# A change to a kernel

A Trainium2 kernel in raw Bass. Each change is traced through the code before it is run; then its result is given, and at the end why.

## The inputs

From the reference program:

~~~python
kernel_name = 'mk_decoder_postln_d1_seqx_r4_542f23'
~~~

The reference program's inputs, by name, type and shape:

~~~text
x: float32 [8, 512, 256]
ctx_1024: float32 [8, 512, 256]
L0_attn_Wqkv: float32 [256, 768]
L0_attn_Wout: float32 [256, 256]
L0_xattn_w_q: float32 [256, 256]
L0_xattn_b_q: float32 [256]
L0_xattn_w_k: float32 [256, 256]
L0_xattn_b_k: float32 [256]
L0_xattn_w_v: float32 [256, 256]
L0_xattn_b_v: float32 [256]
L0_xattn_w_o: float32 [256, 256]
L0_xattn_b_o: float32 [256]
L0_ffn_gate_w: float32 [8, 256]
L0_ffn_we_gate: float32 [8, 256, 256]
L0_ffn_we_up: float32 [8, 256, 256]
L0_ffn_we_down: float32 [8, 256, 256]
L0_ffn_ws_gate: float32 [512, 256]
L0_ffn_ws_up: float32 [512, 256]
L0_ffn_ws_down: float32 [256, 512]
~~~

## The kernel

This version passes the check below. Parts that the changes do not touch are left out, as marked.

~~~python
import concourse.bass as bass
from concourse import mybir
from contextlib import ExitStack
from dataclasses import dataclass, field
import numpy as np
F32 = mybir.dt.float32
F32R = mybir.dt.float32r
ALU = mybir.AluOpType
ACT = mybir.ActivationFunctionType
AX = mybir.AxisListType
P = 128
B, T, D = 8, 512, 256
# ... lines 13 to 18 left out
NSC, RING = 3, 4
SKIP_AT, SKIP = 13, 2
LEAD = 7
# ... lines 22 to 24 left out
STEPS = NG * TT
# ... lines 26 to 41 left out
        12: [("ln1", 1, -3), ("xt", 0, -1)], 13: [("nm1", 0, -2)], 14: [("xt", 1, -1)], 15: [("q", 0, 1)],
    },
    SECOND: {
        0: [("qf", 0, 1), ("k", 0, 1)], 1: [("nm1", 1, -2), ("ot0", 0, 0)], 2: [("kf", 0, 1), ("ot0", 1, 0), ("q", 1, 1)],
        3: [("ot0", 2, 0), ("k", 1, 1)], 4: [("qf", 1, 1), ("ot0", 3, 0)], 5: [("nm1", 2, -2), ("kf", 1, 1), ("v", 0, 1)],
        6: [("nt0", 0, 0), ("x1b", 0, -1)], 7: [("nt0", 1, 0)], 8: [("w0", 0, 0)], 9: [("nm1", 3, -2), ("w0", 1, 0)],
        10: [("v", 1, 1), ("ln0", 0, 0)], 11: [("ln0", 1, 0)], 12: [("c", 0, -1)], 13: [("nm0", 0, 1)], 15: [("cq", 0, -1)],
    },
}
S0 = {
    0: [("qf", 0, 1), ("k", 0, 1)], 1: [("nm0", 1, 0)], 2: [("kf", 0, 1), ("q", 1, 1)], 3: [("k", 1, 1)], 4: [("qf", 1, 1)],
    5: [("nm0", 2, 0), ("kf", 1, 1), ("v", 0, 1)], 9: [("nm0", 3, 0)], 10: [("v", 1, 1)], 11: [("x", 0, 2)], 13: [("nm0", 0, 1)],
    15: [("q", 0, 2)],
}
S1 = {
    0: [("qf", 0, 2), ("k", 0, 2)], 1: [("nm0", 1, 1), ("ot0", 0, 0)], 2: [("kf", 0, 2), ("ot0", 1, 0), ("q", 1, 2)],
    3: [("ot0", 2, 0), ("k", 1, 2)], 4: [("qf", 1, 2), ("ot0", 3, 0)], 5: [("nm0", 2, 1), ("kf", 1, 2), ("v", 0, 2)],
    6: [("nt0", 0, 0)], 7: [("nt0", 1, 0)], 8: [("w0", 0, 0)], 9: [("nm0", 3, 1), ("w0", 1, 0)], 10: [("v", 1, 2), ("ln0", 0, 0)],
    11: [("ln0", 1, 0)], 12: [("c", 0, 0), ("xt", 0, 0)], 13: [("nm0", 0, 2)], 14: [("xt", 1, 0)], 15: [("cq", 0, 0)],
}
S2 = {
    0: [("ck", 0, 0)], 1: [("nm0", 1, 2), ("ot0", 0, 1)], 2: [("ot0", 1, 1), ("cq", 1, 0)],
    3: [("ot0", 2, 1), ("ck", 1, 0)], 4: [("ot0", 3, 1), ("cv", 0, 0)], 5: [("nm0", 2, 2), ("cv", 1, 0)], 6: [("nt0", 0, 1), ("x1b", 0, 0)],
    7: [("nt0", 1, 1)], 8: [("w0", 0, 1)], 9: [("nm0", 3, 2), ("w0", 1, 1)], 10: [("ln0", 0, 1)], 11: [("ln0", 1, 1), ("x", 0, 3)],
    12: [("xt", 0, 1)], 13: [("nm1", 0, 0)], 14: [("xt", 1, 1)], 15: [("q", 0, 3)],
}
S7 = {11: [("ln1", 0, -3), ("c", 0, -1)], 15: [("cq", 0, -1)]}
C5 = {
    0: [("ck", 0, 6)], 1: [("nm1", 1, 5), ("ot0", 0, 7)], 2: [("ot0", 1, 7), ("cq", 1, 6)],
    3: [("ot0", 2, 7), ("ck", 1, 6)], 4: [("ot0", 3, 7), ("cv", 0, 6)], 5: [("nm1", 2, 5), ("cv", 1, 6)], 6: [("nt0", 0, 7), ("x1b", 0, 6)],
    7: [("nt0", 1, 7)], 8: [("w0", 0, 7)], 9: [("nm1", 3, 5), ("w0", 1, 7)], 10: [("ln0", 0, 7)], 11: [("ln0", 1, 7), ("c", 0, 7)],
    12: [("xt", 0, 7)], 13: [("nm1", 0, 6)], 14: [("xt", 1, 7)], 15: [("cq", 0, 7)],
}
C6 = {
    0: [("ck", 0, 7)], 1: [("nm1", 1, 6), ("ot1", 0, 5)], 2: [("ot1", 1, 5), ("cq", 1, 7)],
    3: [("ot1", 2, 5), ("ck", 1, 7)], 4: [("ot1", 3, 5), ("cv", 0, 7)], 5: [("nm1", 2, 6), ("cv", 1, 7)], 7: [("nt1", 0, 5)],
    8: [("nt1", 1, 5)], 9: [("nm1", 3, 6), ("w1", 0, 5)], 10: [("w1", 1, 5)], 11: [("ln1", 0, 5)], 12: [("ln1", 1, 5)],
    13: [("nm1", 0, 7)], 14: [("x1b", 0, 7)],
}
AHEAD = 3
GATE = B + 3
C7 = {
    0: [("c", 0, B)], 1: [("nm1", 1, 7), ("ot1", 0, 6)], 2: [("ot1", 1, 6)], 3: [("ot1", 2, 6)], 4: [("ot1", 3, 6), ("c", 0, B + 1)],
    5: [("nm1", 2, 7)], 6: [("nt1", 0, 6)], 7: [("nt1", 1, 6)], 8: [("w1", 0, 6), ("c", 0, B + 2)],
    9: [("nm1", 3, 7), ("w1", 1, 6), ("c", 0, B + 3)], 10: [("xt", 0, B), ("ln1", 0, 6)], 11: [("xt", 1, B), ("ln1", 1, 6)], 12: [("xt", 0, B + 1)],
    13: [("xt", 1, B + 1)], 14: [("xt", 0, B + 2), ("x1b", 0, 8)], 15: [("xt", 1, B + 2)],
}
PER = {"q": 2, "k": 2, "v": 2, "ck": 2, "cv": 2, "xt": 2, "cq": 2, "nt0": 2, "nt1": 2, "w0": 2, "w1": 2,
       "ot0": TT, "ot1": TT, "nm0": NG, "nm1": NG, "x": 1, "c": 1}
AFTER_ACT = ("ck", "cq", "xt", "nt0", "nt1")
SPLIT = ("q", "k", "ck", "cq", "xt", "nt0", "nt1", "nm0", "nm1", "x", "c")
def exists(b):
    return not isinstance(b, int) or 0 <= b < B
def shifted(table, k):
    return {s: [(kind, n, k + off) for kind, n, off in table[s] if exists(k + off)] for s in table}
@dataclass
class Half:
    name: str
    table: dict
    before: object
    cur: tuple = None
    nxt: tuple = None
    prv: tuple = None
    older: tuple = None
    tail: tuple = None
    k: object = None
    loads: dict = field(default_factory=dict)
    own: dict = field(default_factory=dict)
    cross: dict = field(default_factory=dict)
    stacks: dict = field(default_factory=dict)
    result: dict = field(default_factory=dict)
    clear: object = None
    def behind(self, s):
        if s:
            return [(*t, self.slots) for t in self.table.get(s - 1, [])]
        return [(*t, self.before.slots) for t in self.before.table.get(STEPS - 1, [])] if self.before else []
    def maxima(self, s):
        if s >= STEPS - LEAD:
            inst, first = self.nxt, TT * (s - (STEPS - LEAD))
        else:
# ... lines 122 to 128 stand in the diff
                users += [None] * SKIP
            for j in range(HG):
                if turn:
                    users.append(("max", *turn[j]))
                users += [t for t in self.table.get(s, []) if is_job(t[0]) and j == job_at(t[0])]
        return users
    def owners(self):
        last = self.before.owners() if self.before else [None] * RING
        for i, user in enumerate(self.ring_users(), self.base):
            last[i % RING] = user or last[i % RING]
        return last
    @property
    def base(self):
        if self.name in ("first", "second") or not self.before:
            return 0
        return (self.before.base + len(self.before.ring_users())) % RING
    @property
    def slots(self):
        return {u[0:2] if u[0] != "max" else ("max", u[1][0], u[2]): i % RING
                for i, u in enumerate(self.ring_users(), self.base) if u}
def is_job(kind):
    return kind in PER and kind not in ("x", "c")
def job_at(kind):
    return NM_AT if kind in ("nm0", "nm1") else JOB_AT
BANK_AT = {(SELF, 0): 1, (SELF, 1): 2, (CROSS, B - 2): 2, (CROSS, B - 1): 0}
def score_bank(inst, n):
    at = inst[0] if not isinstance(inst[1], int) else BANK_AT.get(inst, inst[0])
    return (n + at) % NSC
def previous(inst):
    a, b = inst
    if a == SELF:
        before = (CROSS, b - 3) if exists(b - 3) else (SELF, b - 1)
    else:
        before = (SELF, b + LAG) if exists(b + LAG) else (CROSS, b - 1)
    return alive(before)
def values_room(inst):
    return 2 if isinstance(inst[1], int) and inst in ((SELF, 1), (CROSS, B - 2)) else inst[0]
def alive(inst):
    return inst if exists(inst[1]) else None
def stacks_of(cur, nxt, prv):
    return {0: (cur, prv, 3), 4: (nxt, cur, 0), 8: (nxt, cur, 1), 12: (nxt, cur, 2)}
def first(k, before=None):
    cur, nxt, prv = alive((SELF, k)), alive((CROSS, k - 2)), alive((CROSS, k - 3))
    return Half("first", shifted(TASKS[FIRST], k), before, cur, nxt, prv, alive((SELF, k - 1)), prv,
                k=k, loads={2: [("x", k + 1), ("xin", k)]}, cross={1: (k - 2, 0), 6: (k - 2, 1)},
                stacks=stacks_of(cur, nxt, prv), result={14: k - 3}, clear=k)
def second(k, before=None):
    cur, nxt, prv = alive((CROSS, k - 2)), alive((SELF, k + 1)), alive((SELF, k))
    return Half("second", shifted(TASKS[SECOND], k), before, cur, nxt, prv, alive((CROSS, k - 3)), prv,
                k=k, loads={2: [("c", k - 1)]}, own={3: (k + 1, 0), 7: (k + 1, 1)}, stacks=stacks_of(cur, nxt, prv))
def before_loop():
    lead = first(-1)
    lead.loads, lead.clear = {}, None
    own = second(-1, lead)
    own.loads = {8: [("x", 1)]}
    own.table = {**own.table, 11: [("x", 0, 1)], 15: [("q", 0, 1)]}
    s0, s1, s2, c0 = (SELF, 0), (SELF, 1), (SELF, 2), (CROSS, 0)
    own0 = Half("own0", S0, own, s0, s1, None, None, None, loads={2: [("xin", 0), ("x", 2)]}, own={3: (1, 0), 7: (1, 1)},
                stacks=stacks_of(s0, s1, None), clear=0)
    own1 = Half("own1", S1, own0, s1, s2, s0, None, s0, loads={2: [("c", 0)], 11: [("xin", 1)]}, own={3: (2, 0), 7: (2, 1)},
                stacks=stacks_of(s1, s2, s0), clear=1)
    own2 = Half("own2", S2, own1, s2, c0, s1, s0, s1, loads={2: [("x", 3)], 11: [("xin", 2)]}, cross={1: (0, 0), 6: (0, 1)},
                stacks=stacks_of(s2, c0, s1), clear=2)
    out = second(2, own2)
    out.older = s1
    return [lead, own, own0, own1, own2, out]
def behind_loop():
    s7, c4, c5, c6, c7 = (SELF, B - 1), (CROSS, B - 4), (CROSS, B - 3), (CROSS, B - 2), (CROSS, B - 1)
    seventh = first(B - 1, second(B - 2))
    seventh.table = {**seventh.table, **shifted(S7, B - 1)}
    seventh.loads[2].append(("c", B - 2))
    fifth = Half("cross5", C5, seventh, c5, c6, s7, c4, s7, loads={2: [("c", B - 1)]}, cross={1: (B - 2, 0), 6: (B - 2, 1)},
                 stacks=stacks_of(c5, c6, s7))
    sixth = Half("cross6", C6, fifth, c6, c7, c5, s7, c5, loads={9: [("ahead", 0)], 12: [("ahead", 1), ("ahead", 2)]},
                 cross={1: (B - 1, 0), 6: (B - 1, 1)},
                 stacks=stacks_of(c6, c7, c5), result={14: B - 3})
    last = Half("cross7", C7, sixth, c7, None, c6, c5, c6, loads={0: [("ahead", 3)]}, stacks={0: (c7, c6, 3)}, result={14: B - 2})
    post = Half("post", shifted(TASKS[FIRST], B + 2), last, None, None, c7, c6, c7, result={14: B - 1})
    return [seventh, fifth, sixth, last, post]
def upto(kind, b, n):
# ... lines 209 to 215 left out
def attention_phase(nc, x, xT, cT, w_att, tables, b_cols, bo_rows, x2, hbm_self, hbm_cross, slots_x, sums,
# ... lines 217 to 221 left out
    with ExitStack() as ctx:
# ... lines 223 to 262 left out
        ps_ring = ctx.enter_context(nc.psum_tensor("ps_ring", [P, RING, T], F32))
# ... lines 264 to 284 left out
        def every_period(eng, half):
            for h in before_loop():
                half(h)
            for k in range(3, B - 1):
                half(first(k, second(k - 1)))
                half(second(k, first(k)))
# ... lines 291 to 667 left out
        def _(dve):
# ... lines 669 to 776 left out
            def half(h):
                slots = h.slots
                for s in range(STEPS):
                    turn = h.maxima(s)
# ... lines 781 to 786 left out
                    for kind, n, b, of in behind:
                        if kind not in ("nm0", "nm1") and not (turn and kind in AFTER_ACT):
                            task(kind, n, b, of.get((kind, n)))
                    for j in range(HG):
                        if j == 1 and turn:
# ... lines 792 to 798 left out
                        if turn:
                            inst, n = turn[j]
# ... lines 801 to 805 left out
        def _(pe):
# ... lines 807 to 835 left out
            def turn(n, slot, src):
                for t in range(TT):
                    ins = nc.tensor.transpose(bank(slot)[:, P * t:P * t + P], src[:, t, P * n:P * n + P], ident[:, :])
                return ins
            def job(kind, n, b, slot):
# ... lines 841 to 855 left out
                elif kind in ("nt0", "nt1"):
                    a = kind[2]
                    pe.wait_ge(read[f"ot{a}"], upto(f"ot{a}", b, TT - 1))
                    ins = turn(n, slot, on)
# ... lines 860 to 863 left out
                elif kind == "xt" and is_ahead(b):
                    pe.wait_ge(in_sem["xin"], (b + 1) * 16)
                    ins = turn(n, slot, rows_ahead(b - B))
                elif kind == "xt":
                    pe.wait_ge(ln_done[SELF], b * TT + TT)
                    ins = turn(n, slot, x1)
# ... lines 870 to 929 left out
            def half(h):
# ... lines 931 to 934 left out
                owners, slots = (h.before.owners() if h.before else [None] * RING), h.slots
# ... lines 936 to 940 left out
                for s in range(STEPS):
                    turn = h.maxima(s)
                    for j in range(HG):
# ... lines 944 to 950 left out
                        if turn:
                            inst, n = turn[j]
# ... lines 953 to 970 left out
I = 256
# ... lines 972 to 1018 left out
    step(v.tensor_reduce(mx, logits, axis=AX.X, op=ALU.max))
    v.tensor_tensor(shifted, logits, wide(mx), ALU.subtract).then_inc(shift_done, 1)
    eng.wait_ge(rexp_done, i + 1)
    step(v.tensor_reduce(total_e, e, axis=AX.X, op=ALU.add))
    step(v.reciprocal(inv, total_e))
    step(v.tensor_tensor(s, e, wide(inv), ALU.mult))
    step(v.tensor_reduce(top1, s, axis=AX.X, op=ALU.max))
    step(v.tensor_tensor(eq, s, wide(top1), ALU.is_equal))
    step(v.tensor_tensor(cand, eq, number, ALU.mult))
    step(v.tensor_reduce(j1, cand, axis=AX.X, op=ALU.min))
    step(v.tensor_tensor(one, number, wide(j1), ALU.is_equal))
    step(v.scalar_tensor_tensor(out=rest, in0=one, scalar=-2.0, in1=s, op0=ALU.mult, op1=ALU.add))
    step(v.tensor_reduce(top2, rest, axis=AX.X, op=ALU.max))
    step(v.tensor_tensor(eq, rest, wide(top2), ALU.is_equal))
    step(v.tensor_tensor(cand, eq, number, ALU.mult))
    step(v.tensor_reduce(j2, cand, axis=AX.X, op=ALU.min))
# ... lines 1035 to 1037 left out
def moe_phase(nc, x2, slots_x, sums, w_moe, out, x2_out, rooms, banks, held, made):
    with ExitStack() as ctx:
# ... lines 1040 to 1050 left out
        before = sb("before", [P, P], BF16)
# ... lines 1052 to 1104 left out
        def by_pairs(eng, count, body, unit=1):
# ... lines 1106 to 1109 left out
            if count > 4 * unit:
                with eng.Fori(1, count // (2 * unit) - 1) as k:
                    pair(k)
            pair(count // (2 * unit) - 1)
# ... lines 1114 to 1601 left out
            moments(B - 2)
            last_moments()
        @block.tensor
        def _(pe):
            def products(o, pairs):
                parts = ((HI, HI), (HI, LO), (LO, HI))
                for n, (l, r) in enumerate(pairs):
                    for k, (a, b) in enumerate(parts):
                        ins = nc.tensor.matmul(o, l(a), r(b), start=(n == 0 and k == 0),
                                               stop=(n == len(pairs) - 1 and k == len(parts) - 1))
                return ins
            def turn(i, f):
                if f == 0:
                    pe.wait_ge(x_in[i % HELD], 16 * (i // HELD + 1))
                after(pe, xlo_done, (i - AHEAD) * FC + f)
                for t in range(TT):
                    ins = nc.tensor.transpose(ps_t[:, 0, P * t:P * t + P], xin[:, i % HELD, t, P * f:P * f + P],
                                              ident[:, :])
                ins.then_inc(xt_done, 1)
            def count(i):
                pe.wait_ge(step_done, i * ROUTE_STEPS + SELECTED)
                nc.tensor.matmul(counts[:, :, :], before[:, :], sel[:, :, :], start=True, stop=False)
                for d in range(1, TT + 1):
                    ins = nc.tensor.matmul(counts[:, d:, :], ones[:, :], sel[:, 0:TT + 1 - d, :], start=False,
                                           stop=(d == TT))
                ins.then_inc(cnt_done, 1)
            def gate_or_up(j, c, kind):
                i, n = JOBS[j]
                read = h_done if kind else silu_done
                if j == LATE:
                    pe.wait_ge(read, of_chunk(CHUNKS - 2 + c))
                elif j:
                    pe.wait_ge(read, of_job(j - 1, c))
                products(ps_gu[:, 2 * c + kind, :],
                         [(lambda a, f=f: weights[n][:, a, kind, f, P * c:P * c + P], lambda b, f=f: xf[:, i, b, f, :])
                          for f in range(FC)]).then_inc(gu_done, 1)
            def gate_up(j, c):
                for kind in range(2):
                    gate_or_up(j, c, kind)
            def down_pair(j, pair):
                i, n = JOBS[j]
                if pair == 0:
                    pe.wait_ge(hlo_done, of_job(j, IC - 1))
                if j == LATE:
                    pe.wait_ge(ym_done, out_of_chunk(CHUNKS - 2 + pair, CT - 1))
                elif j:
                    pe.wait_ge(ym_done, out_of_job(j - 1, pair))
                for half in range(2):
                    t = P * (2 * pair + half)
                    ins = products(ps_dn[:, pair, D * half:D * half + D],
                                   [(lambda a, c=c: hf[:, j % 2, a, c, t:t + P], lambda b, c=c: weights[n][:, b, 2, c, :])
                                    for c in range(IC)])
                ins.then_inc(dn_done, 1)
            def down(j):
                for pair in range(2):
                    down_pair(j, pair)
            def score(i):
                after(pe, xlo_done, (i - AHEAD) * FC + FC)
                products(ps_t[0:NE, 0, :], [(lambda a, f=f: wg[:, a, f, :], lambda b, f=f: xf[:, i, b, f, :])
                                            for f in range(FC)]).then_inc(products_done, 1)
            def turn_logits(i):
                pe.wait_ge(kept_done, i + 1)
                after(pe, ready, i + 2)
                for t in range(TT):
                    ins = nc.tensor.transpose(logits[:, t, :], by_expert[:, P * t:P * t + P], ident[0:NE, 0:NE])
                ins.then_inc(logits_done, 1)
            def turn_ahead(i):
                pe.wait_ge(kept_done, i)
                turn(i, 0)
            score(1)
            gate_or_up(1, 0, 0)
            pe.wait_ge(consts, 7)
            pe.wait_ge(w_lo, 1)
            count(0)
            gate_or_up(1, 0, 1)
            gate_or_up(1, 1, 0)
            turn_logits(1)
            gate_or_up(1, 1, 1)
            score(2)
            down(0)
            turn_ahead(AHEAD)
            count(1)
            turn_logits(2)
            for i in range(2, B):
                gate_up(i, 0)
                if i + 1 < B:
                    turn(i + 1, 1)
                gate_or_up(i, 1, 0)
                count(i)
                gate_or_up(i, 1, 1)
                if i + 1 < B:
                    score(i + 1)
                down_pair(i - 1, 0)
                if i + 2 < B:
                    turn_ahead(i + 2)
                if i + 1 < B:
                    turn_logits(i + 1)
                down_pair(i - 1, 1)
            def chunk_turn(g, p, c, e):
                pe.wait_ge(xs_in[c], 16 * (e + 1))
                if is_chunk(g - 2):
                    pe.wait_ge(xlo_done, TURNS + g - 1)
                else:
                    pe.wait_ge(xlo_done, TURNS)
                    pe.wait_ge(ready, B + 2)
                for f in range(FC):
                    for t in range(CT):
                        at = CH * f + P * t
                        ins = nc.tensor.transpose(ps_t[:, p, at:at + P], xs[:, c, t, P * f:P * f + P], ident[:, :])
                ins.then_inc(xt_done, 1)
            def chunk_down(g, p, at):
                pe.wait_ge(hlo_done, of_chunk(g))
                if is_chunk(g - 2):
                    pe.wait_ge(ym_done, out_of_chunk(g - 2, CT - 1))
                else:
                    pe.wait_ge(ym_done, out_of_job(LATE - 1, g))
                for t in range(CT):
                    ins = products(ps_dn[:, p, D * t:D * t + D],
                                   [(lambda a, c=c: hf[:, p, a, c, P * t:P * t + P], lambda b, c=c: weights[at][:, b, 2, c, :])
                                    for c in range(IC)])
                ins.then_inc(dn_done, 1)
            def chunk(kk, j):
                g, p, at = chunk_of(kk, j), j % 2, 2 + j // NCH
                if is_chunk(g + 1):
                    chunk_turn(g + 1, 1 - p, (j + 1) % NCH, 2 * kk + (j + 1) // NCH)
                pe.wait_ge(xlo_done, TURNS + g + 1)
                if j % NCH == 0:
                    pe.wait_ge(w_lo, 2 * kk + j // NCH + NSHARED + 1)
                for kind in range(2):
                    pe.wait_ge(h_done if kind else silu_done, of_chunk(g - 2))
                    for c in range(IC):
                        ins = products(ps_gu[:, 2 * p + kind, CH * c:CH * c + CH],
                                       [(lambda a, f=f: weights[at][:, a, kind, f, P * c:P * c + P],
                                         lambda b, f=f: xf[:, B - 2 + p, b, f, 0:CH]) for f in range(FC)])
                    ins.then_inc(gu_done, 1)
                if is_chunk(g - 1):
                    chunk_down(g - 1, 1 - p, 2 + (j - 1) % (2 * NCH) // NCH)
            pe.wait_ge(w_lo, 2)
            for j in range(B, LATE):
                for c in range(IC):
                    gate_up(j, c)
                down(j - 1)
            chunk_turn(0, 0, 0, 0)
            down(LATE - 1)
            by_pairs(pe, CHUNKS, chunk, NCH)
            gate_up(LATE, 0)
            chunk_down(CHUNKS - 1, (CHUNKS - 1) % 2, 3)
            gate_up(LATE, 1)
            for j in range(LATE + 1, NJ):
                for c in range(IC):
                    gate_up(j, c)
                down(j - 1)
            down(NJ - 1)
SCRATCH = {"x2": [TOKENS + CAP, D], "hbm_self": [FC, P, SLOTS, T], "hbm_cross": [FC, P, SLOTS, T],
           "slots_x": [CHUNKS, P, CT, ROW], "sums": [TOKENS + CAP, D]}
BANKS = {"ps_gu": 4, "ps_dn": 2, "ps_t": 2}
def banks_ahead(nc):
    with ExitStack() as ctx:
        return [ctx.enter_context(nc.psum_tensor(name, [P, n, T], F32)) for name, n in BANKS.items()]
HELD_ROOMS = {"ident": [P, P], "wg": [P, 2, FC, NE], "wgraw": [P, FC, NE], "idx": [P, 2, TT, NE], "tok": [P, TT, 1],
              "spare": [P, NCH, CT, 1], "by_expert": [NE, T], "r4": [P, 8, TT, 1], "r32": [P, 9, TT, NE],
              "choice": [P, 2, TT, NE], "sel": [P, TT + 1, NE]}
HELD_TYPES = {"wg": F32R, "sel": BF16}
def program(nc, ap, scratch, out):
    with ExitStack() as ctx:
        x2_out = ctx.enter_context(nc.semaphore("x2_out"))
        made = [ctx.enter_context(nc.semaphore(n)) for n in ("gu_done", "products_done", "kept_done", "logits_done", "shift_done", "rexp_done", "step_done")]
# ... lines 1769 to 1819 left out
~~~

## The check

Each version is built for the chip and then run in the instruction-level simulator with its race detector on. The run must end, and the outputs must be finite and agree with the reference within bounds. A version can fail by a data race, a semaphore race, a deadlock, NaN or inf, wrong values, a read of memory that it has not written, or a refusal by the build. The simulator fills memory that was never written with NaN and refuses most reads of bytes that still belong to an earlier tile.

## Change 1, to the kernel above

~~~diff
--- before.py
+++ after.py
@@ -122,7 +122,7 @@
             inst, first = self.cur, TT * (s + LEAD)
         return [(inst, n) for n in range(first, first + TT)] if inst and first < NMAX else []
     def ring_users(self):
-        users = []
+        users = [] if self.before else [None] * (RING - 1)
         for s in range(STEPS):
             turn = self.maxima(s)
             if self.name == "second" and s == SKIP_AT:
~~~

### Trace

1. The single hunk changes the seed of `users` in `ring_users()`. A `Half` whose `before` is None now starts with `RING - 1` = 3 empty ring entries. This touches the indices derived from that list: `slots`, `owners()` and `base`, meaning which of the four `ps_ring` banks a user is said to occupy. No semaphore or tensor shape changes.

2. Which halves lack `before`? In `before_loop`, only `lead = first(-1)`. In `every_period`, the loop calls `first(k, second(k - 1))` and `second(k, first(k))`. The inner object is built without a `before`, and so is `second(B - 2)` inside `seventh`. These inner objects describe the half that was just emitted.

3. Does padding `lead` break the prologue? `lead` is emitted with its own padded `slots`, and `own` receives that same object as `before`. Emission and description agree. `own` is named "second", so its `base` is 0, and the waits come from `owners()`. Own0, own1, own2 and `out` chain on real objects. This part closes.

4. The loop at k = 3: `out = second(2, own2)` was emitted with `before` set, so it is unpadded with base 0. Then `first(3, second(2))` describes it with a fresh `second(2)`, which is padded by 3. A user at real slot r is described as (r + 3) % 4.

5. Length of the second half. Its jobs by step are 1, 2, 2, 2, 1, 2, 1, 1, 1, 2, 1, 0, 0, 1, 0, 1 = 18. With `LEAD` = 7, `maxima` covers steps 9 to 15 and step 0 if NMAX is 32, which gives 32 users at four per step. The skip adds 2. The total is 52, a multiple of 4, which agrees with every loop half having base 0. NMAX and HG are in left-out lines; 32 and 4 fit this count.

6. Where is the last job? Step 15 has `("cq", 0, -1)` among max0 to max3. `JOB_AT` is left out. If it were 0, cq would be index 48, slot 0, and in the passing code PE's next max0 in slot 0 would wait for cq's read. But `cq` is in `AFTER_ACT`, so with a turn active the vector side excludes it from the early loop, leaving the `if j == 1 and turn:` block, after max0. That would already hang, so 0 is excluded. `JOB_AT` = 1 gives index 49, slot 1, freed exactly before max1, which matches the `j == 1` placement.

7. After the change, the fresh `second(2)` puts cq at index 52, slot 0. `first(3)` has a turn at step 0, starting at `TT * (0 + LEAD)` = 28. PE writes turn[0] into ring slot 0 of the new half, because base is 0. The owner of slot 0 from `h.before.owners()` is now cq instead of max1. PE therefore waits, before turn[0], for cq to be read.

8. Can the vector side read cq first? At step 0 it skips cq in the early loop, and at j = 0 it takes `inst, n = turn[j]`, whose scores PE has not written. The cq task comes at j = 1. `SPLIT` lists `cq`, which suggests that both evacuating engines must have read it. PE waits on Vector's cq read, Vector waits on PE's turn[0], and neither moves. VectorE's queue is strict FIFO, as the Trainium skill's TensorE page states, so the later cq task cannot overtake.

9. Is there another fault? `behind(0)` takes cq's bank from `self.before.slots`, now 0 instead of 1, so ScalarE would copy max1's scores. The write to that bank is earlier in PE order, and the next write waits for cq, so this read alone gives wrong data. If `JOB_AT` were 2 or 3, cq would be described in slot 1 or 2. The cycle would not close, and wrong values would remain.

10. The q job at FIRST's step 15 has the same misplacement, but `q` is not in `AFTER_ACT` and is read before max0. It gives wrong values, not a cycle.

11. Weighing: the description of the preceding half is certainly off by three slots from the first loop half. Corruption is certain if the run gets that far. The `j == 1` ordering points to a cycle at the first loop half's turn[0], met before any output is compared. A bank race is possible but less supported. The forecast is a hang, with wrong values as the main alternative.

Verdict before the run: it deadlocks (chance of passing: 3 in 100).

### Result

The version failed with a data race.

~~~text
PsumBankConflict: PSUM bank conflict (core 0): Activation READ(ps_ring) and the earlier DVE READ(ps_ring) both use PSUM bank 6, partitions 0-31, and nothing orders them: the earlier instruction is DVE instruction #411 and engine Activation is only synchronized with DVE instructions through #408.
Prior Instruction I-6236 : DVE TensorReduce wait:S[smax0]>=220 out=[dt.float32@nm_set+21:[[32, 128], [1, 1]]] in=[dt.float32@ps_ring_set+1024:[[2048, 128], [1, 512]]] op=AluOpType.max axis=AxisListType.X negate=True  update:S[max0]++1
Current Instruction I-2915 : ACT Activation wait:S[cq_done]>=3 out=[dt.float32r@stage_set:[[4096, 128], [1, 512]]] in=[dt.float32@ps_ring_set+1024:[[2048, 128], [1, 512]], dt.float32@bcol_set:[[6, 128], [1, 1]], 1, 0] func=ActivationFunctionType.Identity  update:S[cq_hi]++1
~~~

## Trying a fix

Steps 4 and 9 found this: `out = second(2, own2)` is unpadded, but `first(3, second(2))` describes it padded. `cq`, likely in slot 3, is read at slot 2, `ps_ring_set+1024`, bank 6, beside DVE #411's max. Only the emitted `first(-1)` may be padded.

~~~diff
--- before.py
+++ after.py
@@ -123,5 +123,5 @@
         return [(inst, n) for n in range(first, first + TT)] if inst and first < NMAX else []
     def ring_users(self):
-        users = [] if self.before else [None] * (RING - 1)
+        users = [None] * (RING - 1) if self.name == "first" and self.k == -1 else []
         for s in range(STEPS):
             turn = self.maxima(s)
~~~

Every fresh `second(k - 1)`, `first(k)` and `second(B - 2)` again describes the unpadded half that was emitted, so `slots` and `owners()` agree in the loop and behind it. Only `lead` keeps its three empty entries, and `own` receives that same object. The remaining risk is an unprinted setup use of ring slot 3 before `lead`, but the failing run got past the prologue with this padding, which outweighs it. Chance of passing: 92 in 100.

The patched version passed the check.

The run confirms that padding only the emitted `first(-1)` removes the conflict and passes the check; the patched version was not run on a chip. The patch cures the fault and adds no wait. It gives up padding only on inner objects that describe a half and are never emitted. `JOB_AT` is not printed, but a read at slot 2 under a map shifted by three puts cq truly in slot 3. No other printed place needs mending.

## Why change 1 failed

The rule comes from the message and the Trainium skill's PSUM page: two engines on one bank × quadrant at the same time collide, reads against reads included. Before the change, a fresh `second(k - 1)` and the emitted half gave the same `slots`, so cq's wait also covered the bank it read. A chip would be harmed: overlap raises `PSUM_COLLISION` and corrupts reads, and cq would take score data in any case.

The trace in hindsight. Steps 2 and 4 found the mismatched map. Step 5 assumed NMAX = 32 and counted 52 entries, which is false. The wait of 220 is 3 × 64 + 28, which fits NMAX = 64, with maxima at all 16 steps and 64 + 18 + 2 = 84 entries. Since 84 is also a multiple of 4, the base of 0 stands.

Step 6 went wrong: "Index 49, slot 1" was picked because it matched `if j == 1 and turn:`, though a job placed after the last maximum can also be evacuated there. The offset points to the last entry, index 51 in the trace's count and 83 in the likely true one, slot 3 in both. Step 7's index 52 and slot 0, step 9's bank 0 with max1's scores, step 8's cycle and the hang forecast in step 11 were all built on that pick. The maximum whose bank cq reads is the last one of step 15. With cq described in slot 2, VectorE takes it at j = 1, before the maximum that reuses slot 2, so that cycle does not arise.

Step 9 found the wrong-bank read but closed it with "this read alone gives wrong data". It checked the PE writes and never the VectorE reduction of the same maximum. For any place after a maximum in step 15, an index one lower belongs to that maximum, so the clash could be seen without `JOB_AT`.

The wrong values named in steps 9 and 10 come from the same mismatch, which the patched version does not have.

To carry over. When a change shifts a computed PSUM ring map, check that the object describing the previous part gets the same shift as the one emitted. For each misdirected read, find the bank's true user and check order against that user's readers on other engines, as well as its writer.
